# A change to a kernel

A Trainium2 kernel in Tile for eight cores. Each change is traced through the code before it is run; then its result is given, and at the end why.

## The inputs

From the reference program:

~~~python
kernel_name = 'mk_macaron_d1_jaxref_r4_24a286'
~~~

The reference program's inputs, by name, type and shape, before any split over the cores:

~~~text
L0_attn_x: bfloat16 [2, 2048, 256]
L0_attn_Wq: bfloat16 [256, 256]
L0_attn_bq: bfloat16 [256]
L0_attn_Wk: bfloat16 [256, 256]
L0_attn_bk: bfloat16 [256]
L0_attn_Wv: bfloat16 [256, 256]
L0_attn_bv: bfloat16 [256]
L0_attn_Wo: bfloat16 [256, 256]
L0_attn_bo: bfloat16 [256]
L0_ffn_gate_w: bfloat16 [16, 256]
L0_ffn_Wg: bfloat16 [16, 512, 256]
L0_ffn_Wu: bfloat16 [16, 512, 256]
L0_ffn_Wd: bfloat16 [16, 256, 512]
L0_ffn_Ws_g: bfloat16 [512, 256]
L0_ffn_Ws_u: bfloat16 [512, 256]
L0_ffn_Ws_d: bfloat16 [256, 512]
~~~

## The kernel

This version passes the check below. Parts that the changes do not touch are left out, as marked.

~~~python
import numpy as np
import ml_dtypes
import concourse.bass as bass
from concourse import mybir
from concourse.libnrt import (
    PhysicalAddress,
    get_dma_mask_from_physical,
    logical_to_physical_core_id,
)
from concourse.kernels.custom_comms.operand import DstId, remote_transfer
BF = mybir.dt.bfloat16
F32 = mybir.dt.float32
I32 = mybir.dt.int32
U32 = mybir.dt.uint32
U16 = mybir.dt.uint16
A = mybir.AluOpType
ACTF = mybir.ActivationFunctionType
AX = mybir.AxisListType
PSUM = bass.MemoryType.PSUM
P = 128
NT = 16
D = 256
FF = 512
T = 16
ITERS = 6
EPS = 1e-5
G4 = ("core_b", "hbm")
SAFE = 64.0
def input_shard_spec():
    return {
        "L0_attn_x": ("core_a", None, None),
        "L0_attn_Wq": (G4, None),
        "L0_attn_Wk": (G4, None),
        "L0_attn_Wv": (G4, None),
        "L0_attn_bq": (G4,),
        "L0_attn_bk": (G4,),
        "L0_ffn_Wg": (G4, None, None),
        "L0_ffn_Wu": (G4, None, None),
        "L0_ffn_Wd": (G4, None, None),
    }
def _consts():
# ... lines 42 to 48 left out
    f["iota16"] = np.tile(np.arange(16, dtype=np.float32), (P, 1))
# ... lines 50 to 55 left out
    sel = np.zeros((P, P), np.float32)
# ... lines 57 to 84 left out
    lq = np.zeros((P, 32))
    lk = np.zeros((P, 32))
# ... lines 87 to 95 left out
    return f, b, rope
def _pack(d, np_dt):
    off, cols, c = {}, [], 0
    for k, v in d.items():
        off[k] = (c, v.shape[1])
        cols.append(v)
        c += v.shape[1]
    return off, np.concatenate(cols, 1).astype(np_dt), c
NODE = 128
SYNC = mybir.DependencyInfo(mybir.DependencyClass.Sync, mybir.DependencyReason.DATA)
def _phys(lg, node_id):
    return logical_to_physical_core_id(lg, node_id, trn_type="TRN2")
def exchange(tc, sends, outs, expect, after=()):
    nc = tc.nc
    with tc.collective(
        replica_groups=[list(range(8))], shared_outs=outs, sems=2
    ) as cc:
        passed = cc.remote_sem_update_broadcast(cc.sems[1]).ins
        same = [_phys(l, 0) for l in range(NODE)] == [_phys(l, 1) for l in range(NODE)]
        for arm in tc.SwitchCoreId([mybir.EngineType.Pool], n=NODE if same else 4 * NODE):
            nid = arm.node_id_4 & 1
            ps = arm.pa.phys
            lg = next(l for l in range(NODE) if _phys(l, nid) == ps)
            me = lg % 8
            taken = 0
            trs = []
            for dst_rank, dst, src, n in sends(me):
                pd = _phys(lg - me + dst_rank, nid)
                free = get_dma_mask_from_physical(ps, pd) & ~taken
                mine = [e for e in range(16) if free >> e & 1][:n]
                assert len(mine) == n, (ps, pd, bin(free))
                m = sum(1 << e for e in mine)
                taken |= m
                pa = PhysicalAddress.from_phys(pd)
                trs.append(
                    remote_transfer(
                        dst_ids=[DstId(rid=pa.rid, pnc=pa.pnc)],
                        dma_engine_mask=m,
                        remote_sem=cc.sems[0].sem,
                        src=src,
                        dst=dst,
                    )
                )
            sent = cc.remote_dma_fused(trs)
            for i in after:
                tc.add_manual_dep(sent.ins, i.name, SYNC, reason="sends what these accumulate")
        cc.wait_inc(cc.sems[0], expect, acquire=outs)
        cc.wait_inc(cc.sems[1], passed.remote_sem_inc(), acquire=outs)
def kernel(tc, ins, outs):
    nc = tc.nc
    V, S, G, PE, SP = nc.vector, nc.scalar, nc.gpsimd, nc.tensor, nc.sync
# ... lines 147 to 158 left out
    with es:
        cst = es.enter_context(tc.tile_pool(name="cst", bufs=1))
        pers = es.enter_context(tc.tile_pool(name="pers", bufs=1))
        x_sb = pers.tile([P, NT, D], BF, name="x_sb", tag="rec")
        xv = x.rearrange("(j p) d -> p j d", p=P)
        SP.dma_start(out=x_sb[:, 0:8], in_=xv[:, 0:8])
        S.dma_start(out=x_sb[:, 8:16], in_=xv[:, 8:16])
        cb = cst.tile([P, bn], BF, name="cb")
        S.dma_start(out=cb[:], in_=bdram[:])
        g_sb = cst.tile([20, D], BF, name="g_sb")
        gw = ins["L0_ffn_gate_w"]
        SP.dma_start(out=g_sb[4:20], in_=gw[:])
        SP.dma_start(out=g_sb[0:4], in_=gw[bass.ds(own * 4, 4), :])
        cf = cst.tile([P, fn], F32, name="cf")
        SP.dma_start(out=cf[:], in_=fdram[:])
        x_own = pers.tile([P, 4, D], BF, name="x_own")
# ... lines 175 to 177 left out
        )
        def F(k):
            o, n = foff[k]
            return cf[:, o : o + n]
        def B(k):
            o, n = boff[k]
            return cb[:, o : o + n]
        ident = B("ident")
        ones = cst.tile([P, P], BF, name="ones")
        V.memset(ones[:], 1.0)
        wT = es.enter_context(tc.tile_pool(name="wT", bufs=1))
        sm = es.enter_context(tc.tile_pool(name="sm", bufs=2))
        work = es.enter_context(tc.tile_pool(name="work", bufs=2))
        wes = contextlib.ExitStack()
        wst = wes.enter_context(tc.tile_pool(name="wst", bufs=2))
        wsg = wst.tile([P, 4, D], BF, name="wsg", bufs=1)
        wsu = wst.tile([P, 4, D], BF, name="wsu", bufs=1)
        wsd = wst.tile([P, 2, FF], BF, name="wsd", bufs=1)
# ... lines 196 to 199 left out
        for e in range(4):
            a = wst.tile([P, 4, D], BF, name="wg", bufs=2)
            G.dma_start(out=a[:], in_=ins["L0_ffn_Wg"][e].rearrange("(f p) d -> p f d", p=P))
            b_ = wst.tile([P, 4, D], BF, name="wu", bufs=2)
            G.dma_start(out=b_[:], in_=ins["L0_ffn_Wu"][e].rearrange("(f p) d -> p f d", p=P))
            c_ = wst.tile([P, 2, FF], BF, name="wd", bufs=2)
            G.dma_start(out=c_[:], in_=ins["L0_ffn_Wd"][e].rearrange("(k p) f -> p k f", p=P))
            wge.append(a), wue.append(b_), wde.append(c_)
        wq_sb = wst.tile([64, 3, D], BF, name="wq_sb", bufs=1)
        for i, n in enumerate(("Wq", "Wk", "Wv")):
            SP.dma_start(out=wq_sb[:, i], in_=ins["L0_attn_" + n][:])
        bqk = wst.tile([64, 2], BF, name="bqk", bufs=1)
        SP.dma_start(out=bqk[:, 0:1], in_=ins["L0_attn_bq"][:].unsqueeze(1))
        SP.dma_start(out=bqk[:, 1:2], in_=ins["L0_attn_bk"][:].unsqueeze(1))
        bv_sb = wst.tile([P, 2], BF, name="bv_sb", bufs=1)
        SP.dma_start(out=bv_sb[:], in_=ins["L0_attn_bv"][:].rearrange("(k p) -> p k", p=P))
        bo_sb = wst.tile([1, D], BF, name="bo_sb", bufs=1)
        SP.dma_start(out=bo_sb[:], in_=ins["L0_attn_bo"][:].unsqueeze(0))
        wo_nat = wst.tile([P, 2, D], BF, name="wo_nat", bufs=1)
        SP.dma_start(out=wo_nat[:], in_=ins["L0_attn_Wo"][:].rearrange("(k p) i -> p k i", p=P))
        tab = [nc.dram_tensor(f"tab{i}", [2048, 264], U16) for i in range(2)]
        accd = [nc.dram_tensor(f"accd{i}", [2048, D], BF) for i in range(2)]
        zero = cst.tile([P, D], BF, name="zero")
# ... lines 223 to 227 left out
        wgT = wT.tile([P, 4, 2, FF], BF, name="wgT")
        wuT = wT.tile([P, 4, 2, FF], BF, name="wuT")
        wdT = wT.tile([P, 4, 4, D], BF, name="wdT")
        wsgT = wT.tile([P, 2, FF], BF, name="wsgT")
        wsuT = wT.tile([P, 2, FF], BF, name="wsuT")
        wsdT = wT.tile([P, 4, D], BF, name="wsdT")
        wqkT = wT.tile([P, 2, 2, P], BF, name="wqkT")
        wvT = wT.tile([P, 2, 64], BF, name="wvT")
        woT = wT.tile([P, 4, D], BF, name="woT")
        bqk_pad = wT.tile([P, 2], F32, name="bqk_pad")
        btot = wT.tile([1, D], BF, name="btot")
        gT = wT.tile([P, 2, 20], BF, name="gT")
        gTf = wT.tile([P, 2, 16], F32, name="gTf")
        gs = wT.tile([P, 20], F32, name="gs")
        def rstd_of(mv, n):
            ve = sm.tile([P, n], F32, name=f"ve{n}")
            G.tensor_scalar(out=ve[:], in0=mv[:, :, 1], scalar1=EPS, scalar2=None, op0=A.add)
            r = sm.tile([P, n], F32, name=f"rstd{n}")
            G.tensor_tensor(out=r[:], in0=ve[:], in1=F("mhalf")[:, :n], op=A.pow)
            return r
        def ln_stats(src, n):
            st = sm.tile([P, n, 6], F32, name=f"st{n}")
            mv = sm.tile([P, n, 2], F32, name=f"mv{n}")
            for j in range(n):
                V.bn_stats(out=st[:, j], in_=src[:, j])
                V.bn_aggr(out=mv[:, j], in_=st[:, j])
            r = rstd_of(mv, n)
            nm = sm.tile([P, n], F32, name=f"nm{n}")
            V.scalar_tensor_tensor(out=nm[:], in0=mv[:, :, 0], scalar=-1.0, in1=r[:], op0=A.mult, op1=A.mult)
            return mv, r, nm
        def transpose_w2(ps, src, dst, eng):
            t = ps.tile([P, 2, FF], BF, tag="tr", bufs=2, name="trt")
            for kd in range(2):
                for f in range(4):
                    PE.transpose(t[:, kd, f * P : f * P + P], src[:, f, kd * P : kd * P + P], ident)
            eng(dst, t[:])
        def transpose_wd(ps, src, dst, eng):
            t = ps.tile([P, 4, D], BF, tag="tr", bufs=2, name="trt")
            for f in range(4):
                for kd in range(2):
                    PE.transpose(t[:, f, kd * P : kd * P + P], src[:, kd, f * P : f * P + P], ident)
            eng(dst, t[:])
        def softmax16(lg, n, width, off):
            mx = sm.tile([P, n], F32, name=f"mx{n}")
            V.tensor_reduce(out=mx[:], in_=lg[:, :, off : off + 16], axis=AX.X, op=A.max)
            V.tensor_tensor(out=lg, in0=lg, in1=mx[:].unsqueeze(2).to_broadcast([P, n, width]), op=A.subtract)
            S.activation(out=lg, in_=lg, func=ACTF.Exp)
            sm_ = sm.tile([P, n], F32, name=f"sum{n}")
            V.tensor_reduce(out=sm_[:], in_=lg[:, :, off : off + 16], axis=AX.X, op=A.add)
            V.reciprocal(out=sm_[:], in_=sm_[:])
            V.tensor_tensor(out=lg, in0=lg, in1=sm_[:].unsqueeze(2).to_broadcast([P, n, width]), op=A.mult)
        def topk(ps, sc):
            thr = sm.tile([P, 4, T], F32, name="thr")
            lo = sm.tile([P, 4], F32, name="lo")
            V.tensor_copy(out=thr[:], in_=F("thr")[:, 0:T].unsqueeze(1).to_broadcast([P, 4, T]))
            for k in range(ITERS):
                cnt = ps.tile([P, 4 * T], F32, tag="e", bufs=2, name="cnt")
                cmp = work.tile([P, NT, 4, T], BF, name="cmp")
# ... lines 286 to 295 left out
                cand = sm.tile([P, 4, T], F32, name="cand")
# ... lines 297 to 300 left out
                lo = sm.tile([P, 4], F32, name="lo")
                V.tensor_reduce(out=lo[:], in_=cand[:], axis=AX.X, op=A.max)
                if k + 1 < ITERS:
                    thr = sm.tile([P, 4, T], F32, name="thr")
# ... lines 305 to 310 left out
            hi = sm.tile([P, 4], F32, name="hi")
            V.tensor_scalar(out=hi[:], in0=lo[:], scalar1=2.0 ** (-4 * ITERS), scalar2=None, op0=A.add)
            scv = sc.rearrange("p j e -> p e j")
            M = sm.tile([P, 4, 2, NT], BF, name="M")
            ge = sm.tile([P, 4, NT], BF, name="ge")
# ... lines 316 to 319 left out
            cs = ps.tile([P, 2, P], F32, tag="e", bufs=2, name="cs")
            PE.matmul(cs[:, 0], ones[:], mf, start=True, stop=True)
            PE.matmul(cs[:, 1], B("ut"), mf, start=True, stop=True)
            tot = sm.tile([P, P], F32, name="tot")
            V.tensor_copy(out=tot[:], in_=cs[:, 0])
            inc = sm.tile([P, P], F32, name="inc")
            V.tensor_tensor_scan(out=inc[:], data0=tot[:], data1=tot[:], initial=0.0, op0=A.add, op1=A.bypass)
            exc = sm.tile([P, 4, 2 * NT], F32, name="exc")
            ef = exc[:].rearrange("p e c -> p (e c)")
            V.tensor_tensor(out=ef, in0=inc[:], in1=tot[:], op=A.subtract)
            pw = sm.tile([P, 4, 2 * NT], F32, name="pw")
            V.tensor_tensor(out=pw[:], in0=exc[:], in1=exc[:, :, 0:1].to_broadcast([P, 4, 2 * NT]), op=A.subtract)
            pwf = pw[:].rearrange("p e c -> p (e c)")
            V.tensor_tensor(out=pwf, in0=pwf, in1=cs[:, 1], op=A.add)
            V.tensor_tensor(out=pwf, in0=pwf, in1=mf, op=A.mult)
            pos = sm.tile([P, 4, NT], F32, name="pos")
            V.tensor_tensor(out=pos[:], in0=pw[:, :, 0:NT], in1=pw[:, :, NT : 2 * NT], op=A.add)
            V.scalar_tensor_tensor(out=pos[:], in0=ge[:], scalar=-4096.0, in1=pos[:], op0=A.mult, op1=A.add)
            V.tensor_scalar(out=pos[:], in0=pos[:], scalar1=4096.0, scalar2=None, op0=A.add)
            return pos
        def route(ps, pos):
            pf = pos[:].rearrange("p e j -> p (e j)")
            pi = sm.tile([P, 64], I32, name="pi")
            V.tensor_copy(out=pi[:], in_=pf)
            hi = sm.tile([P, 64], I32, name="chi")
            lo = sm.tile([P, 64], I32, name="clo")
            V.tensor_scalar(out=hi[:], in0=pi[:], scalar1=4, scalar2=None, op0=A.logical_shift_right)
            V.tensor_scalar(out=lo[:], in0=pi[:], scalar1=15, scalar2=None, op0=A.bitwise_and)
            io = F("iota16").unsqueeze(1).to_broadcast([P, 64, 16])
            Ah = work.tile([P, 64, 16], BF, name="Ah", bufs=1)
            Bl = work.tile([P, 64, 2, 16], BF, name="Bl", bufs=1)
            V.tensor_tensor(out=Ah[:], in0=hi[:].unsqueeze(2).to_broadcast([P, 64, 16]), in1=io, op=A.is_equal)
            b0 = work.tile([P, 64, 16], BF, name="b0", bufs=1)
            V.tensor_tensor(out=b0[:], in0=lo[:].unsqueeze(2).to_broadcast([P, 64, 16]), in1=io, op=A.is_equal)
            V.tensor_scalar(out=Bl[:, :, 0], in0=b0[:], scalar1=F("pidx"), scalar2=None, op0=A.mult)
            for e in range(4):
                G.tensor_tensor(
                    out=Bl[:, 16 * e : 16 * e + 16, 1], in0=b0[:, 16 * e : 16 * e + 16],
                    in1=F("iota16").unsqueeze(2).to_broadcast([P, 16, 16]), op=A.mult,
                )
            t16 = ps.tile([16, 4, 32], F32, tag="e", bufs=2, name="t16")
            for e in range(4):
                for j in range(NT):
                    c = 16 * e + j
                    PE.matmul(t16[:, e], Ah[:, c], Bl[:, c].rearrange("p a b -> p (a b)"), start=(j == 0), stop=(j == NT - 1))
            t16s = sm.tile([16, 128], BF, name="t16s")
            V.tensor_copy(out=t16s[:], in_=t16[:].rearrange("p a b -> p (a b)"))
            sp = ps.tile([P, 2, 128], F32, tag="e", bufs=2, name="sp")
            so, _ = boff["spread"]
            for k in range(2):
                PE.matmul(sp[:, k], cb[0:16, so + k * P : so + k * P + P], t16s[:], start=True, stop=True)
            pr = sm.tile([P, 16, 16], F32, name="pr")
            V.tensor_tensor(
                out=pr[:], in0=sp[:].rearrange("p k (c b) -> p (k c) b", b=16),
                in1=F("maskm").unsqueeze(1).to_broadcast([P, 16, 16]), op=A.mult,
            )
            rr = sm.tile([P, 8, 2], F32, name="rr")
            V.tensor_reduce(out=rr[:].rearrange("p a b -> p (a b)"), in_=pr[:], axis=AX.X, op=A.add)
            idx = sm.tile([P, 2, 4], I32, name="idx")
            V.scalar_tensor_tensor(
                out=idx[:].rearrange("p k e -> p (k e)"), in0=rr[:, :, 1], scalar=128.0, in1=rr[:, :, 0], op0=A.mult, op1=A.add
            )
            return idx
        def ffn(ps, stage, sc, xoT, base, x2f=None):
            pos = topk(ps, sc)
            idx = route(ps, pos)
            xg = []
            for e in range(4):
                for k in range(2):
                    t = work.tile([P, 264], U16, name="xg", bufs=8)
                    G.indirect_dma_start(
                        out=t[:], out_offset=None, in_=tab[stage][:],
                        in_offset=bass.IndirectOffsetOnAxis(ap=idx[:, k, e : e + 1].bitcast(U32), axis=0),
                    )
                    xg.append(t)
            def glu(xT, wg, wu, n, hname):
                h = work.tile([P, 4, n], BF, name=hname, tag="h", bufs=2)
                step = 512 // n
                for f0 in range(0, 4, step):
                    gp = ps.tile([P, step, n], F32, tag="g", bufs=2, name="gp")
                    up = ps.tile([P, step, n], F32, tag="u", bufs=2, name="up")
# ... lines 401 to 407 left out
                    ga = work.tile([P, step, n], BF, name="ga", bufs=3)
                    S.activation(out=ga[:], in_=gp[:], func=ACTF.Gelu)
                    V.scalar_tensor_tensor(
                        out=h[:, f0 : f0 + step], in0=ga[:], scalar=0.5, in1=up[:], op0=A.mult, op1=A.mult
                    )
                return h
            hs = glu(xoT, wsgT, wsuT, 512, "hs")
            acc = pers.tile([P, 4, D], F32, name="acc")
            for a2 in range(2):
                o = ps.tile([P, 2, D], F32, tag="e", bufs=2, name="so")
                for a in range(2):
                    for f in range(4):
# ... lines 420 to 422 left out
                        )
                V.tensor_tensor(out=acc[:, 2 * a2 : 2 * a2 + 2], in0=o[:], in1=base[:, 2 * a2 : 2 * a2 + 2], op=A.add)
            scat = []
            for e in range(4):
                tp = ps.tile([P, 2, 256], BF, tag="tr", bufs=2, name="tp")
                for kd in range(2):
                    for k in range(2):
                        PE.transpose(tp[:, kd, k * P : k * P + P], xg[2 * e + k][:, kd * P : kd * P + P].bitcast(BF), ident)
                xgT = work.tile([P, 2, 256], BF, name="xgT")
                V.tensor_copy(out=xgT[:], in_=tp[:])
                h = glu(xgT, wgT[:, e], wuT[:, e], 256, "he")
                o = ps.tile([P, 2, D], F32, tag="e", bufs=2, name="eop")
# ... lines 435 to 437 left out
                for k in range(2):
                    w = xg[2 * e + k][:, 256:264].bitcast(F32)[:, e : e + 1]
                    eo = work.tile([P, D], BF, name="eo", bufs=4)
                    S.activation(out=eo[:], in_=o[:, k], func=ACTF.Copy, scale=w)
                    sd = G.indirect_dma_start(
                        out=accd[stage][:], out_offset=bass.IndirectOffsetOnAxis(ap=idx[:, k, e : e + 1].bitcast(U32), axis=0),
                        in_=eo[:], in_offset=None, compute_op=A.add,
                    ).ins
                    if k == 1:
                        tc.declare_no_dep(sd, scat[-1], reason="the two halves of one expert's slots hold different tokens")
                    for o_ in scat[2 * e - 2 : 2 * e] if e else []:
                        tc.add_manual_dep(sd, o_.name, SYNC, reason="accumulates after the previous expert")
                    scat.append(sd)
            rec = pers.tile([P, 4, 4, D], BF, name="rec", tag="rec")
            def sends(me):
                b0 = me - me % 4
                return [
                    (b0 + w, rec[:, me % 4], accd[stage][512 * w : 512 * w + 512, :].rearrange("(a p) d -> p a d", p=P), 4)
                    for w in range(4)
                ]
            exchange(tc, sends, [rec[:]], 16, scat[-2:])
            res = pers.tile([P, 4, D], F32, name="res")
            for a2 in range(2):
                o = ps.tile([P, 2, D], F32, tag="e", bufs=2, name="rs")
                for s in range(4):
                    PE.matmul(
                        o[:].rearrange("p a d -> p (a d)"), ident,
                        rec[:, s, 2 * a2 : 2 * a2 + 2].rearrange("p a d -> p (a d)"),
                        start=(s == 0), stop=(s == 3),
                    )
                V.tensor_tensor(out=res[:, 2 * a2 : 2 * a2 + 2], in0=o[:], in1=acc[:, 2 * a2 : 2 * a2 + 2], op=A.add)
            return res
        with tc.tile_pool(name="ps1", bufs=1, space=PSUM) as ps, tc.tile_pool(name="f1", bufs=1) as f1:
            g0 = ps.tile([P, 2, 20], BF, tag="tr", bufs=2, name="g0")
            for kd in range(2):
                PE.transpose(g0[:, kd], g_sb[:, kd * P : kd * P + P], ident[0:20, 0:20])
            V.tensor_copy(out=gT[:], in_=g0[:])
            V.tensor_copy(out=gTf[:], in_=g0[:, :, 4:20])
            g1 = ps.tile([P, 20], F32, tag="e", bufs=2, name="g1")
# ... lines 477 to 479 left out
            raw = ps.tile([P, NT, 20], F32, tag="e", bufs=2, name="raw")
            for q in range(4):
                t = ps.tile([P, 2, 512], BF, tag="tr", bufs=2, name="xt")
                for kd in range(2):
                    for j in range(4):
                        PE.transpose(t[:, kd, j * P : j * P + P], x_sb[:, 4 * q + j, kd * P : kd * P + P], ident)
                xT = work.tile([P, 2, 512], BF, name="xT")
                S.copy(out=xT[:], in_=t[:])
                for j in range(4):
                    for kd in range(2):
                        PE.matmul(raw[:, 4 * q + j], xT[:, kd, j * P : j * P + P], gT[:, kd], start=(kd == 0), stop=(kd == 1))
            mv, rs, nm = ln_stats(x_sb, NT)
            lg = f1.tile([P, NT, 20], F32, name="lg")
            V.tensor_tensor(
                out=lg[:], in0=nm[:].unsqueeze(2).to_broadcast([P, NT, 20]),
                in1=gs[:].unsqueeze(1).to_broadcast([P, NT, 20]), op=A.mult,
            )
            lr = f1.tile([P, NT, 20], F32, name="lr")
            V.tensor_tensor(out=lr[:], in0=raw[:], in1=rs[:].unsqueeze(2).to_broadcast([P, NT, 20]), op=A.mult)
            V.tensor_tensor(out=lg[:], in0=lg[:], in1=lr[:], op=A.add)
            softmax16(lg[:], NT, 20, 4)
            tabs = work.tile([P, NT, 264], U16, name="tabs", tag="st", bufs=1)
            V.tensor_copy(out=tabs[:, :, 256:264].bitcast(F32), in_=lg[:, :, 0:4])
            for j in range(NT):
                S.activation(
                    out=tabs[:, j, 0:256].bitcast(BF), in_=x_sb[:, j], func=ACTF.Identity, scale=rs[:, j : j + 1], bias=nm[:, j : j + 1]
                )
            SP.dma_start(out=tab[0][:].rearrange("(j p) c -> p j c", p=P), in_=tabs[:])
            mvo, rso, nmo = ln_stats(x_own, 4)
            xno = f1.tile([P, 4, D], BF, name="xno")
            for a in range(4):
                V.tensor_scalar(
                    out=xno[:, a], in0=x_own[:, a], scalar1=rso[:, a : a + 1], scalar2=nmo[:, a : a + 1], op0=A.mult, op1=A.add
                )
            t = ps.tile([P, 2, 512], BF, tag="tr", bufs=2, name="xt")
            for kd in range(2):
                for a in range(4):
                    PE.transpose(t[:, kd, a * P : a * P + P], xno[:, a, kd * P : kd * P + P], ident)
            xnoT = f1.tile([P, 2, 512], BF, name="xnoT")
            S.copy(out=xnoT[:], in_=t[:])
            sc_copy = lambda o, i: S.copy(out=o, in_=i)
            transpose_w2(ps, wsg, wsgT[:], sc_copy)
            transpose_w2(ps, wsu, wsuT[:], sc_copy)
# ... lines 523 to 528 left out
            for i in range(2):
                t = ps.tile([P, 2, P], F32, tag="e", bufs=2, name="wqp")
                for kd in range(2):
                    PE.matmul(t[:, kd], wq_sb[:, i, kd * P : kd * P + P], B("permq")[0:64], start=True, stop=True)
                S.copy(out=wqkT[:, i], in_=t[:])
            t = ps.tile([P, 2, 64], F32, tag="e", bufs=2, name="wvp")
            for kd in range(2):
                PE.matmul(t[:, kd], wq_sb[:, 2, kd * P : kd * P + P], ident[0:64, 0:64], start=True, stop=True)
            S.copy(out=wvT[:], in_=t[:])
            t = ps.tile([P, 2], F32, tag="e", bufs=2, name="bqp")
            PE.matmul(t[:], B("permq")[0:64], bqk[:], start=True, stop=True)
            V.tensor_copy(out=bqk_pad[:], in_=t[:])
            wop = wst.tile([P, 2, 16, 32], BF, name="wop", bufs=1)
            V.memset(wop[:], 0.0)
            V.tensor_copy(out=wop[:, :, :, 0:16], in_=wo_nat[:].rearrange("p k (h i) -> p k h i", i=16))
            for s in range(4):
                t = ps.tile([P, D], BF, tag="tr", bufs=2, name="wot")
                for k in range(2):
                    PE.transpose(t[:, k * P : k * P + P], wop[:, k, 4 * s : 4 * s + 4].rearrange("p h i -> p (h i)"), ident)
                S.copy(out=woT[:, s], in_=t[:])
            wnT = wst.tile([P, 2, D], BF, name="wnT", bufs=1)
            t = ps.tile([P, 2, D], BF, tag="tr", bufs=2, name="wnt")
            for ki in range(2):
                for ko in range(2):
                    PE.transpose(t[:, ki, ko * P : ko * P + P], wo_nat[:, ko, ki * P : ki * P + P], ident)
            S.copy(out=wnT[:], in_=t[:])
            t = ps.tile([1, D], F32, tag="e", bufs=2, name="btp")
            for ki in range(2):
                PE.matmul(t[:], bv_sb[:, ki : ki + 1], wnT[:, ki], start=(ki == 0), stop=(ki == 1))
            V.tensor_tensor(out=btot[:], in0=t[:], in1=bo_sb[:], op=A.add)
            mv1, rs1, nm1 = ln_stats(x1, 4)
            xn1 = f1.tile([P, 4, D], BF, name="xn1")
            for a in range(4):
                V.tensor_scalar(
                    out=xn1[:, a], in0=x1[:, a], scalar1=rs1[:, a : a + 1], scalar2=nm1[:, a : a + 1], op0=A.mult, op1=A.add
                )
            t = ps.tile([P, 2, 512], BF, tag="tr", bufs=2, name="xt")
            for kd in range(2):
                for a in range(4):
                    PE.transpose(t[:, kd, a * P : a * P + P], xn1[:, a, kd * P : kd * P + P], ident)
            xn1T = pers.tile([P, 2, 512], BF, name="xn1T")
            S.copy(out=xn1T[:], in_=t[:])
        wes.close()
        xall = pers.tile([P, 4, 2, 512], BF, name="xall", tag="part")
        exchange(
            tc,
            lambda me: [
                (me - me % 4 + w, xall[:, me % 4].rearrange("p k t -> p (k t)"), xn1T[:].rearrange("p k t -> p (k t)"), 4)
                for w in range(4)
            ],
            [xall[:]],
            16,
        )
        recy = pers.tile([P, 4, 512], BF, name="recy")
        with tc.tile_pool(name="at", bufs=1) as at:
            ropet = work.tile([P, 2048], F32, name="ropet", tag="st", bufs=1)
            for h in range(4):
                SP.dma_start(out=ropet[32 * h : 32 * h + 32], in_=rdram[:])
            Qt = at.tile([P, 2048], BF, name="Qt")
            Kt = at.tile([P, 2048], BF, name="Kt")
            Vt = at.tile([P, NT, 4, 32], BF, name="Vt")
            V.memset(Vt[:], 1.0)
            yT = at.tile([P, 4, 512], BF, name="yT")
            with tc.tile_pool(name="ps2", bufs=1, space=PSUM) as ps:
                for o in range(4):
                    for i, dst in ((0, Qt), (1, Kt)):
                        t = ps.tile([P, 512], F32, tag="qk", bufs=2, name="qk")
                        for kd in range(2):
                            PE.matmul(t[:], wqkT[:, i, kd], xall[:, o, kd], start=(kd == 0), stop=(kd == 1))
                        tr = at.tile([P, 512], BF, name="qkr", bufs=3)
                        V.scalar_tensor_tensor(
                            out=tr[:], in0=t[:], scalar=bqk_pad[:, i : i + 1], in1=ropet[:, o * 512 : o * 512 + 512],
                            op0=A.add, op1=A.mult,
                        )
                        t2 = ps.tile([P, 512], F32, tag="qk2", bufs=2, name="qk2")
                        PE.matmul(t2[:], B("msum"), tr[:], start=True, stop=True)
                        if i == 0:
                            S.copy(out=dst[:, o * 512 : o * 512 + 512], in_=t2[:])
                        else:
                            S.activation(
                                out=dst[:, o * 512 : o * 512 + 512], in_=t2[:], func=ACTF.Identity, bias=F("onesb"), scale=1.0
                            )
                    tv = ps.tile([P, 4, 64], F32, tag="v", bufs=2, name="tv")
                    for a in range(4):
                        for kd in range(2):
                            PE.matmul(tv[:, a], xall[:, o, kd, a * P : a * P + P], wvT[:, kd], start=(kd == 0), stop=(kd == 1))
                    V.tensor_copy(
                        out=Vt[:, 4 * o : 4 * o + 4, :, 0:16], in_=tv[:].rearrange("p a (h i) -> p a h i", i=16)
                    )
            with tc.tile_pool(name="ps3", bufs=1, space=PSUM) as ps:
                for Q in (3, 2, 1, 0):
                    items = []
                    nd = [(kt, h, 0) for kt in range(4 * Q) for h in range(4)]
                    for i in range(0, len(nd), 3):
                        items.append(nd[i : i + 3])
                    for i in range(4):
                        for hp in range(2):
                            items.append([(4 * Q + i, 2 * hp + hh, i * P) for hh in range(2)])
                    O = ps.tile([P, 512], F32, tag="O", bufs=2, name="O")
                    last = 4 * Q + 3
                    def emit_s(g):
                        t = ps.tile([P, 3, 512], F32, tag="S", bufs=2, name="St")
                        c0 = g[0][2]
                        for n, (kt, h, _) in enumerate(g):
                            PE.matmul(
                                t[:, n, c0:512], Kt[32 * h : 32 * h + 32, kt * P : kt * P + P],
                                Qt[32 * h : 32 * h + 32, Q * 512 + c0 : Q * 512 + 512], start=True, stop=True,
                            )
                        p = at.tile([P, 3, 512], BF, name="Pt", bufs=4)
                        S.activation(out=p[:, 0 : len(g), c0:512], in_=t[:, 0 : len(g), c0:512], func=ACTF.Exp, scale=0.25)
                        if g[0][0] >= 4 * Q:
                            V.tensor_tensor(
                                out=p[:, 0 : len(g), c0 : c0 + P], in0=p[:, 0 : len(g), c0 : c0 + P],
                                in1=B("tri").unsqueeze(1).to_broadcast([P, len(g), P]), op=A.mult,
                            )
                        return p
                    def emit_pv(g, p):
                        c0 = g[0][2]
                        for n, (kt, h, _) in enumerate(g):
                            PE.matmul(
                                O[32 * h : 32 * h + 32, c0:512], Vt[:, kt, h], p[:, n, c0:512],
                                start=(kt == 0), stop=(kt == last), skip_group_check=True,
                            )
                    prev = None
                    for g in items:
                        p = emit_s(g)
                        if prev is not None:
                            emit_pv(*prev)
                        prev = (g, p)
                    emit_pv(*prev)
                    os_ = at.tile([P, 512], F32, name="os_", bufs=1)
                    V.tensor_copy(out=os_[:], in_=O[:])
                    dn = ps.tile([P, 512], F32, tag="O", bufs=2, name="dn")
                    PE.matmul(dn[:], F("sel"), os_[:], start=True, stop=True)
                    rd = at.tile([P, 512], F32, name="rd", bufs=1)
                    V.reciprocal(out=rd[:], in_=dn[:])
                    V.tensor_tensor(out=yT[:, Q], in0=os_[:], in1=rd[:], op=A.mult)
            exchange(
                tc,
                lambda me: [(me - me % 4 + w, recy[:, me % 4], yT[:, w], 4) for w in range(4)],
                [recy[:]],
                16,
            )
        with tc.tile_pool(name="ps4", bufs=1, space=PSUM) as ps, tc.tile_pool(name="f2", bufs=1) as f2:
            x2 = pers.tile([P, 4, D], F32, name="x2")
            for a2 in range(2):
                o = ps.tile([P, 2, D], F32, tag="e", bufs=2, name="wo")
                for a in range(2):
                    for s in range(4):
                        PE.matmul(
                            o[:, a], recy[:, s, (2 * a2 + a) * P : (2 * a2 + a + 1) * P], woT[:, s], start=(s == 0), stop=False
                        )
                    PE.matmul(o[:, a], ones[0:1, :], btot[:], start=False, stop=True)
                V.tensor_tensor(out=x2[:, 2 * a2 : 2 * a2 + 2], in0=o[:], in1=x1[:, 2 * a2 : 2 * a2 + 2], op=A.add)
            mv2, rs2, nm2 = ln_stats(x2, 4)
            xn2 = f2.tile([P, 4, D], F32, name="xn2")
            for a in range(4):
                V.tensor_scalar(
                    out=xn2[:, a], in0=x2[:, a], scalar1=rs2[:, a : a + 1], scalar2=nm2[:, a : a + 1], op0=A.mult, op1=A.add
                )
            xn2b = pers.tile([P, 4, D], BF, name="xn2b")
            S.copy(out=xn2b[:], in_=xn2[:])
            xn2T = f2.tile([P, 2, 512], F32, name="xn2T")
            xn2Tb = f2.tile([P, 2, 512], BF, name="xn2Tb")
            for kd in range(2):
                t = ps.tile([P, 512], F32, tag="tr", bufs=2, name="x2t")
                for a in range(4):
                    PE.transpose(t[:, a * P : a * P + P], xn2[:, a, kd * P : kd * P + P], F("ident"))
                V.tensor_copy(out=xn2T[:, kd], in_=t[:])
                S.copy(out=xn2Tb[:, kd], in_=t[:])
            lp = ps.tile([P, 4, 16], F32, tag="e", bufs=2, name="lp")
            for a in range(4):
                for kd in range(2):
                    PE.matmul(lp[:, a], xn2T[:, kd, a * P : a * P + P], gTf[:, kd], start=(kd == 0), stop=(kd == 1))
            lg2 = f2.tile([P, 4, 16], F32, name="lg2")
            V.tensor_copy(out=lg2[:], in_=lp[:])
            softmax16(lg2[:], 4, 16, 0)
            scs = pers.tile([P, 4, 4, 4], F32, name="scs")
            V.tensor_copy(out=scs[:], in_=lg2[:].rearrange("p a (w e) -> p w a e", w=4))
            scr = pers.tile([P, 4, 4, 4], F32, name="scr")
            xr = pers.tile([P, 4, 4, D], BF, name="xr", tag="rec")
            def sends2(me):
                b0, o = me - me % 4, me % 4
                r = []
                for w in range(4):
                    r.append((b0 + w, scr[:, o].rearrange("p a e -> p (a e)"), scs[:, w].rearrange("p a e -> p (a e)"), 1))
                    r.append((b0 + w, xr[:, o].rearrange("p a d -> p (a d)"), xn2b[:].rearrange("p a d -> p (a d)"), 3))
                return r
            exchange(tc, sends2, [scr[:], xr[:]], 16)
            t2v = tab[1][:].rearrange("(j p) c -> p j c", p=P)
            SP.dma_start(out=t2v[:, :, 0:256], in_=xr[:].rearrange("p o a d -> p (o a) d").bitcast(U16))
            sc2 = f2.tile([P, NT, 4], F32, name="sc2")
            V.tensor_copy(out=sc2[:], in_=scr[:].rearrange("p o a e -> p (o a) e"))
            S.dma_start(out=t2v[:, :, 256:264], in_=sc2[:].bitcast(U16))
            y = ffn(ps, 1, sc2[:], xn2Tb[:], x2)
            yb = pers.tile([P, 4 * D], BF, name="yb")
            V.tensor_copy(out=yb[:], in_=y[:].rearrange("p a d -> p (a d)"))
            yall = work.tile([P, 8, 4 * D], BF, name="yall", tag="st", bufs=1)
            with tc.collective(replica_groups=[list(range(8))], shared_outs=[yall[:]], sems=1) as cc:
                (recv,) = cc.sems
                inc = cc.remote_dma_broadcast_einops(yall[:], yb[:], remote_sem=recv, repeat="R p f -> S p R f")
                cc.wait_inc(recv, inc, acquire=[yall[:]])
            ov = out.rearrange("(r a p) d -> p r a d", r=8, p=P)
            for i, eng in enumerate((SP, S)):
                for r in range(4 * i, 4 * i + 4):
                    eng.dma_start(out=ov[:, r], in_=yall[:, r].rearrange("p (a d) -> p a d", d=D))
~~~

## The check

Each version is built for the chip and then run in the instruction-level simulator with its race detector on. The run must end, and the outputs must be finite and agree with the reference within bounds. A version can fail by a data race, a semaphore race, a deadlock, NaN or inf, wrong values, a read of memory that it has not written, or a refusal by the build. The simulator fills memory that was never written with NaN and refuses most reads of bytes that still belong to an earlier tile. Tile gives a tile its slot at its first write; tiles of one tag take their slots in the order in which the code first writes them, while other ready work may be reordered; a deadlock over slots is found when the kernel is built.

## Change 1, to the kernel above

~~~diff
--- before.py
+++ after.py
@@ -589,80 +589,164 @@
             Vt = at.tile([P, NT, 4, 32], BF, name="Vt")
             V.memset(Vt[:], 1.0)
             yT = at.tile([P, 4, 512], BF, name="yT")
-            with tc.tile_pool(name="ps2", bufs=1, space=PSUM) as ps:
-                for o in range(4):
-                    for i, dst in ((0, Qt), (1, Kt)):
-                        t = ps.tile([P, 512], F32, tag="qk", bufs=2, name="qk")
-                        for kd in range(2):
-                            PE.matmul(t[:], wqkT[:, i, kd], xall[:, o, kd], start=(kd == 0), stop=(kd == 1))
-                        tr = at.tile([P, 512], BF, name="qkr", bufs=3)
-                        V.scalar_tensor_tensor(
-                            out=tr[:], in0=t[:], scalar=bqk_pad[:, i : i + 1], in1=ropet[:, o * 512 : o * 512 + 512],
-                            op0=A.add, op1=A.mult,
-                        )
-                        t2 = ps.tile([P, 512], F32, tag="qk2", bufs=2, name="qk2")
-                        PE.matmul(t2[:], B("msum"), tr[:], start=True, stop=True)
-                        if i == 0:
-                            S.copy(out=dst[:, o * 512 : o * 512 + 512], in_=t2[:])
+            def qkv(ps, o, wide):
+                tb = slice(o * 512, o * 512 + 512)
+                def bank(n):
+                    return ps.tile([P, 512], F32, tag="O", bufs=2, name=n)[:]
+                if wide:
+                    pj = ps.tile([P, 2, 512], F32, tag="S", bufs=3, name="pj")
+                    rt = ps.tile([P, 2, 512], F32, tag="S", bufs=3, name="rt")
+                for i, dst in ((0, Qt), (1, Kt)):
+                    t = pj[:, i] if wide else bank("pj1")
+                    for kd in range(2):
+                        PE.matmul(t, wqkT[:, i, kd], xall[:, o, kd], start=(kd == 0), stop=(kd == 1))
+                    tr = at.tile([P, 512], BF, name="qkr", bufs=3)
+                    V.scalar_tensor_tensor(
+                        out=tr[:], in0=t, scalar=bqk_pad[:, i : i + 1], in1=ropet[:, tb], op0=A.add, op1=A.mult,
+                    )
+                    t2 = rt[:, i] if wide else bank("rt1")
+                    PE.matmul(t2, B("msum"), tr[:], start=True, stop=True)
+                    if i == 1:
+                        V.tensor_scalar(out=dst[:, tb], in0=t2, scalar1=F("onesb"), scalar2=None, op0=A.add)
+                    elif wide:
+                        S.copy(out=dst[:, tb], in_=t2)
+                    else:
+                        V.tensor_copy(out=dst[:, tb], in_=t2)
+                tv = ps.tile([P, 4, 64], F32, tag="O", bufs=2, name="tv")
+                for a in range(4):
+                    for kd in range(2):
+                        PE.matmul(tv[:, a], xall[:, o, kd, a * P : a * P + P], wvT[:, kd], start=(kd == 0), stop=(kd == 1))
+                V.tensor_copy(
+                    out=Vt[:, 4 * o : 4 * o + 4, :, 0:16], in_=tv[:].rearrange("p a (h i) -> p a h i", i=16)
+                )
+            def groups_of(Q):
+                bk = [[(kt, h, 0, 0, 512)] for kt in range(4 * Q) for h in range(4)]
+                d = 4 * Q
+                bk += [[(d, h, 0, 0, 512)] for h in range(4)]
+                bk += [[(d + 1, h, 0, 128, 384), (d + 3, h, 384, 384, 128)] for h in range(4)]
+                bk += [[(d + 2, h, 0, 256, 256), (d + 2, h + 1, 256, 256, 256)] for h in (0, 2)]
+                return [bk[i : i + 2] for i in range(0, len(bk), 2)]
+            def attention(ps, order, before):
+                final = order[-1]
+                def emit_s(Q, g):
+                    t = ps.tile([P, 2, 512], F32, tag="S", bufs=3, name="St")
+                    for n, bank in enumerate(g):
+                        for kt, h, off, c0, w in bank:
+                            PE.matmul(
+                                t[:, n, off : off + w], Kt[32 * h : 32 * h + 32, kt * P : kt * P + P],
+                                Qt[32 * h : 32 * h + 32, Q * 512 + c0 : Q * 512 + c0 + w], start=True, stop=True,
+                            )
+                    p = at.tile([P, 2, 512], BF, name="Pt", bufs=6)
+                    S.activation(out=p[:], in_=t[:], func=ACTF.Exp, scale=0.25)
+                    if g[0][0][0] >= 4 * Q:
+                        tri = B("tri").unsqueeze(1).to_broadcast([P, 2, P])
+                        if len(g[0]) == 1:
+                            vs = [p[:, :, 0:P]]
+                        elif g[0][1][2] == 256:
+                            vs = [p[:, n].rearrange("p (a b) -> p a b", a=2)[:, :, 0:P] for n in range(2)]
                         else:
-                            S.activation(
-                                out=dst[:, o * 512 : o * 512 + 512], in_=t2[:], func=ACTF.Identity, bias=F("onesb"), scale=1.0
+                            vs = [p[:, :, off : off + P] for off in (0, 384)]
+                        for v in vs:
+                            V.tensor_tensor(out=v, in0=v, in1=tri, op=A.mult)
+                    return p
+                def norm(Q, O, c):
+                    w = c[1] - c[0]
+                    cs = slice(*c)
+                    dn = at.tile([P, w], F32, name=f"dn{w}", bufs=1)
+                    V.stream_shuffle(dn[:], O[:, cs], [16 + i % 16 for i in range(32)])
+                    rd = at.tile([P, w], F32, name=f"rd{w}", bufs=1)
+                    V.reciprocal(out=rd[:], in_=dn[:])
+                    V.tensor_tensor(out=yT[:, Q, cs], in0=O[:, cs], in1=rd[:], op=A.mult)
+                def emit_pv(Q, g, p, O, idx, total):
+                    for n, bank in enumerate(g):
+                        for kt, h, off, c0, w in bank:
+                            PE.matmul(
+                                O[32 * h : 32 * h + 32, c0 : c0 + w], Vt[:, kt, h], p[:, n, off : off + w],
+                                start=(kt == 0), stop=(kt == 4 * Q + 2), skip_group_check=True,
                             )
-                    tv = ps.tile([P, 4, 64], F32, tag="v", bufs=2, name="tv")
-                    for a in range(4):
-                        for kd in range(2):
-                            PE.matmul(tv[:, a], xall[:, o, kd, a * P : a * P + P], wvT[:, kd], start=(kd == 0), stop=(kd == 1))
-                    V.tensor_copy(
-                        out=Vt[:, 4 * o : 4 * o + 4, :, 0:16], in_=tv[:].rearrange("p a (h i) -> p a h i", i=16)
-                    )
+                    if idx == total - 1:
+                        if Q == final:
+                            norm(Q, O, (256, 512))
+                        else:
+                            norm(Q, O, (0, 512))
+                    elif Q == final and idx == total - 2:
+                        norm(Q, O, (0, 256))
+                todo = []
+                for Q in order:
+                    gs_ = groups_of(Q)
+                    O = ps.tile([P, 512], F32, tag="O", bufs=2, name="O")
+                    for n, g in enumerate(gs_):
+                        for f in before.get((Q, n), ()):
+                            f()
+                        todo.append((Q, g, emit_s(Q, g), O, n, len(gs_)))
+                        if len(todo) > 2:
+                            emit_pv(*todo.pop(0))
+                for t in todo:
+                    emit_pv(*t)
+            flag = at.tile([1, 1], I32, name="flag")
+            def guard(ps):
+                n2 = ps.tile([P, 512], F32, tag="O", bufs=2, name="n2")
+                for c in range(4):
+                    for t, w, i in ((Qt, "lq", 0), (Kt, "lk", 1)):
+                        sq = at.tile([P, 512], BF, name="sq", bufs=2)
+                        V.tensor_tensor(out=sq[:], in0=t[:, c * 512 : c * 512 + 512], in1=t[:, c * 512 : c * 512 + 512], op=A.mult)
+                        PE.matmul(n2[32 * c : 32 * c + 32], B(w), sq[:], start=(i == 0), stop=(i == 1), skip_group_check=True)
+                nm_ = at.tile([P, 1], F32, name="n2m")
+                V.tensor_reduce(out=nm_[:], in_=n2[:], axis=AX.X, op=A.max)
+                nt = ps.tile([1, P], F32, tag="O", bufs=2, name="n2t")
+                PE.transpose(nt[:], nm_[:], F("ident"))
+                n8 = at.tile([1, 32], F32, name="n8")
+                V.tensor_reduce(out=n8[:], in_=nt[:].rearrange("p (c k) -> p k c", c=4), axis=AX.X, op=A.max)
+                n4 = at.tile([1, 4], F32, name="n4")
+                V.tensor_tensor(out=n4[:], in0=n8[:, 0:4], in1=n8[:, 4:8], op=A.mult)
+                n1 = at.tile([1, 1], F32, name="n1")
+                V.tensor_reduce(out=n1[:], in_=n4[:], axis=AX.X, op=A.max)
+                V.tensor_scalar(out=flag[:], in0=n1[:], scalar1=(4.0 * SAFE) ** 2, scalar2=None, op0=A.is_gt)
+            def true_max():
+                with tc.tile_pool(name="psm", bufs=1, space=PSUM) as ps:
+                    red = at.tile([P, 64, 4], F32, name="red")
+                    V.memset(red[:], -1e30)
+                    for h in range(4):
+                        for qt in range(NT):
+                            for c in range(qt // 4 + 1):
+                                n = min(4, qt + 1 - 4 * c) * P
+                                t = ps.tile([P, 512], F32, tag="m", bufs=4, name="mt")
+                                PE.matmul(
+                                    t[:, 0:n], Qt[32 * h : 32 * h + 32, qt * P : qt * P + P],
+                                    Kt[32 * h : 32 * h + 32, c * 512 : c * 512 + n], start=True, stop=True,
+                                )
+                                if c == qt // 4:
+                                    V.scalar_tensor_tensor(
+                                        out=t[:, n - P : n], in0=B("ut"), scalar=-1e30, in1=t[:, n - P : n], op0=A.mult, op1=A.add
+                                    )
+                                V.tensor_reduce(out=red[:, 16 * h + qt, c : c + 1], in_=t[:, 0:n], axis=AX.X, op=A.max)
+                    mneg = at.tile([P, 64], F32, name="mneg")
+                    V.tensor_reduce(out=mneg[:], in_=red[:], axis=AX.X, op=A.max)
+                    V.tensor_scalar(out=mneg[:], in0=mneg[:], scalar1=-1.0, scalar2=None, op0=A.mult)
+                    for i in range(3):
+                        hb = at.tile([P, 64], BF, name="hb", bufs=1)
+                        V.tensor_copy(out=hb[:], in_=mneg[:])
+                        V.tensor_tensor(out=mneg[:], in0=mneg[:], in1=hb[:], op=A.subtract)
+                        t = ps.tile([64, P], BF, tag="m", bufs=4, name="mtt")
+                        PE.transpose(t[:], hb[:], ident)
+                        hs_ = at.tile([64, P], BF, name="hs_", bufs=1)
+                        V.tensor_copy(out=hs_[:], in_=t[:])
+                        for h in range(4):
+                            SP.dma_start(
+                                out=Qt[32 * h + 16 + i : 32 * h + 17 + i, :].rearrange("o (a b) -> o a b", a=NT), in_=hs_[16 * h : 16 * h + 16, :]
+                            )
             with tc.tile_pool(name="ps3", bufs=1, space=PSUM) as ps:
-                for Q in (3, 2, 1, 0):
-                    items = []
-                    nd = [(kt, h, 0) for kt in range(4 * Q) for h in range(4)]
-                    for i in range(0, len(nd), 3):
-                        items.append(nd[i : i + 3])
-                    for i in range(4):
-                        for hp in range(2):
-                            items.append([(4 * Q + i, 2 * hp + hh, i * P) for hh in range(2)])
-                    O = ps.tile([P, 512], F32, tag="O", bufs=2, name="O")
-                    last = 4 * Q + 3
-                    def emit_s(g):
-                        t = ps.tile([P, 3, 512], F32, tag="S", bufs=2, name="St")
-                        c0 = g[0][2]
-                        for n, (kt, h, _) in enumerate(g):
-                            PE.matmul(
-                                t[:, n, c0:512], Kt[32 * h : 32 * h + 32, kt * P : kt * P + P],
-                                Qt[32 * h : 32 * h + 32, Q * 512 + c0 : Q * 512 + 512], start=True, stop=True,
-                            )
-                        p = at.tile([P, 3, 512], BF, name="Pt", bufs=4)
-                        S.activation(out=p[:, 0 : len(g), c0:512], in_=t[:, 0 : len(g), c0:512], func=ACTF.Exp, scale=0.25)
-                        if g[0][0] >= 4 * Q:
-                            V.tensor_tensor(
-                                out=p[:, 0 : len(g), c0 : c0 + P], in0=p[:, 0 : len(g), c0 : c0 + P],
-                                in1=B("tri").unsqueeze(1).to_broadcast([P, len(g), P]), op=A.mult,
-                            )
-                        return p
-                    def emit_pv(g, p):
-                        c0 = g[0][2]
-                        for n, (kt, h, _) in enumerate(g):
-                            PE.matmul(
-                                O[32 * h : 32 * h + 32, c0:512], Vt[:, kt, h], p[:, n, c0:512],
-                                start=(kt == 0), stop=(kt == last), skip_group_check=True,
-                            )
-                    prev = None
-                    for g in items:
-                        p = emit_s(g)
-                        if prev is not None:
-                            emit_pv(*prev)
-                        prev = (g, p)
-                    emit_pv(*prev)
-                    os_ = at.tile([P, 512], F32, name="os_", bufs=1)
-                    V.tensor_copy(out=os_[:], in_=O[:])
-                    dn = ps.tile([P, 512], F32, tag="O", bufs=2, name="dn")
-                    PE.matmul(dn[:], F("sel"), os_[:], start=True, stop=True)
-                    rd = at.tile([P, 512], F32, name="rd", bufs=1)
-                    V.reciprocal(out=rd[:], in_=dn[:])
-                    V.tensor_tensor(out=yT[:, Q], in0=os_[:], in1=rd[:], op=A.mult)
+                qkv(ps, 0, True)
+                qkv(ps, 1, True)
+                attention(
+                    ps, (1, 0, 2, 3),
+                    {(1, 3): [lambda: qkv(ps, 2, False)], (1, 10): [lambda: qkv(ps, 3, False)], (2, 8): [lambda: guard(ps)]},
+                )
+            bad = nc.values_load(flag[0:1, 0:1], min_val=0, max_val=1)
+            with tc.If(bad):
+                true_max()
+                with tc.tile_pool(name="ps5", bufs=1, space=PSUM) as ps:
+                    attention(ps, (0, 1, 2, 3), {})
             exchange(
                 tc,
                 lambda me: [(me - me % 4 + w, recy[:, me % 4], yT[:, w], 4) for w in range(4)],
~~~

### Trace

1. The diff, hunk by hunk.
   - The `ps2` pool (tags `qk`, `qk2`, `v`) goes; its projections become `qkv(ps, o, wide)` on tags `S` and `O` of `ps3`.
   - `groups_of` replaces `items`: two banks per group, diagonal blocks packed.
   - `attention` replaces the `Q` loop: order (1, 0, 2, 3), `St` `[P, 2, 512]` with bufs=3, `Pt` with bufs=6, lag two.
   - `norm` uses `stream_shuffle` and drops `os_` and the matmul with `F("sel")`.
   - `guard`, `flag`, `values_load`, `tc.If`, `true_max` and a second `attention` in `ps5` are new.

2. PSUM room. `O` is 2 x 1 bank and `S` is 3 x 2 banks, so `ps3` holds 8 banks. `psm` has 4 one-bank slots and closes before `ps5` opens with 8. The sum is exactly full, and it fits.

3. Does the narrow `qkv` jam on `O`? At Q=1, n=2, `todo` reaches 3 and `emit_pv` makes the first write to O(1). The callback for (1, 3) runs after that. It needs `pj1`, `rt1`, `pj1`, `rt1`, `tv`, one at a time, in the other slot. Each is read by one Vector instruction before the next is written: `tr` reads `pj1`, and `msum` then needs `tr`. No chain waits on O(1) itself. For (1, 10) the state is the same, and Q=1 has 26/2 = 13 groups, so index 10 exists. For (2, 8), Q=2 has 42/2 = 21 groups; `n2` and then `nt` use the free slot while O(2) is open, and `nt` needs `nm_`, made by the read of `n2`. When Q changes, O(0) is first written after the last `emit_pv` and `norm` of Q=1. No slot cycle appears.

4. Are the operands written in time? Q=1 reads token blocks 0 and 1, written by the first two wide calls. Q=0 reads block 0. Q=2 needs block 2, written at (1, 3). Q=3 needs block 3, written at (1, 10). `guard` at (2, 8) squares all four chunks, all written by then. `Vt` columns 16:32 keep the 1.0 of the memset, and columns 0:16 come from `tv`. Every read has an earlier writer.

5. Group contents by hand. Q=0: banks `[(0,h,0,0,512)]` x 4, then `[(1,h,0,128,384),(3,h,384,384,128)]` x 4, then `[(2,0,0,256,256),(2,1,256,256,256)]` and the same for heads 2 and 3. Each bank sums to 512 columns, so `S.activation(out=p[:], in_=t[:])` reads no unwritten column. The non-diagonal list has 16Q banks, an even number, so no pair mixes kinds.

6. Masks. A full bank is masked at 0:128. The d+1/d+3 bank is masked at 0 and 384, the diagonal squares of q columns 128 and 384. The d+2 bank is masked at 0 and 256 by `rearrange("p (a b) -> p a b", a=2)[:, :, 0:P]`. The test `g[0][1][2] == 256` is true only for d+2, since d+1 carries 384. These match the causal triangle.

7. Accumulation into `O`. `start=(kt == 0)` comes first for each head and spans all 512 columns of its own 32-partition quadrant. The Trainium skill's PSUM page makes the cleared region the bank times the quadrants written, so the start of head 1 does not clear head 0. Every later piece adds. In the last group only kt = 4Q+2 runs, on columns 256:512, so `norm(Q, O, (0, 256))` at `total - 2` reads finished columns. The same bank is touched by Vector and TensorE there, and bank-level dependencies order those two engines.

8. Do the packed matmuls of `emit_s` share a bank safely? The operands are `Kt[32 * h : 32 * h + 32, ...]` and `Qt[32 * h : 32 * h + 32, ...]`, K=32, so the row tile is set by `h`. The outputs span 128 partitions. In the d+1/d+3 bank both entries carry the same `h`, hence one row tile. In the d+2 bank, head 0 writes `t[:, 0, 0:256]` and head 1 writes `t[:, 0, 256:512]`: row tiles 0 and 32, one 2 KiB bank, all four quadrants. The former code put heads at `t[:, n, c0:512]`, one bank each, so this sharing is new.

9. Does anything order those two? Both are on the TensorE queue with no semaphore between them; Tile gives two TensorE instructions queue order alone, and that does not cover different row tiles. The TensorE page of the Trainium skill has matmuls on distinct row groups starting about 4 ns apart, while 256 columns take over 100 ns, so they overlap. The PSUM page says different row tiles cannot access one PSUM bank at once, software must separate them, and measured runs raised a collision at four or more columns. Disjoint columns do not help. This is met first at the last group of Q=1 and again in every Q. Whether the simulator's detector models it between two TensorE writes is not shown by the code.

10. `O` and `n2` under the same question. The PV matmuls have K=128 and outputs at `32 * h`; the guard matmuls have K=128 and outputs at `32 * c`. These are column tiles on disjoint quadrants, which may share a bank.

11. `norm`. `stream_shuffle` takes one PSUM input, fp32, and gives each quadrant its rows 16..31 as denominators, which are the sums from the ones in `Vt`. `tensor_tensor` has one PSUM input, `O`, and SBUF `rd`. No second PSUM operand exists. The widths 512 and 256 get separate tags.

12. `guard` operands. `nt` is the fp32 transpose of `nm_` with `F("ident")`. `n8` takes the maximum over the four chunks. `flag` receives 0 or 1 as I32, within `max_val=1`. All 128 rows of `n2` are written, since M=32 fills each quadrant. The contents of `lq` and `lk` lie partly in left-out lines of `_consts`.

13. The `If` body. `red` is memset before its partial writes, and `mneg`, `hb` and `hs_` follow in dependency order. Each `mt` tile takes one row tile, in its own bank. The DMA to `Qt` row `32h+16+i` moves 16 x 128 values on both sides. Its `attention` repeats step 8. With ordinary scores the branch is skipped. How `tc.If` takes a bare value is not shown.

14. SBUF growth. `Pt` was 4 x 3 KiB and is 6 x 2 KiB, both 12 KiB. New dn/rd, `sq` and `red` add about 5 KiB net of `os_` and the old `rd`. The total cannot be formed from the printed lines.

15. Weighing. Slots, masks, accumulation and operands close. The open fault is step 9: two row tiles in one bank with nothing between them, on every schedule, because no semaphore can come from Tile there. The forecast is a PSUM bank conflict, with the doubt that the simulator may accept queue order for it, in which case the version would likely pass.

Verdict before the run: it fails with a data race (chance of passing: 46 in 100).

### Result

The version failed with a data race.

~~~text
concourse.bass_interp.WorkerRaceCondition: Worker process crashed during simulation: 1 (exit code 1), 2 (exit code 1), 3 (exit code 1), 4 (exit code 1), 5 (exit code 1), 6 (exit code 1), 7 (exit code 1), 8 (exit code 1)
Worker 1 raised bass_rust.PsumBankConflict: PSUM bank conflict (core 0): PE WRITE(St_2451) and the earlier PE WRITE(St_2451) both use PSUM bank 4, partitions 0-31, and nothing orders them: the earlier instruction is PE instruction #1266 and engine PE is only synchronized with PE instructions through #1242. PSUM collision: two Tensor Engine matmuls from different row tiles (stationary operands at SBUF partitions 0 and 32, tiling mode 32x128) write the same PSUM bank quadrant (partitions 0-127 and 0-127) without ordering. The PE array runs different row tiles of one tiling mode concurrently; on  [cut]
Prior Instruction I-2452 :  PE Matmult wait:S[Activation_88]>=78 out=[dt.float32@St_2451_set:[[1024, 128], [1, 256]]] in=[dt.bfloat16@Qt_2251_set+768:[[2048, 32], [1, 256]], dt.bfloat16@Kt_2252_set+768:[[2048, 32], [1, 128]]] start_tensor_calc=True stop_tensor_calc=True tile_size=(32, 128) tile_position=(0, 0) ldweights=False  layer=timed_kernel
Current Instruction I-2453 :  PE Matmult out=[dt.float32@St_2451_set+256:[[1024, 128], [1, 256]]] in=[dt.bfloat16@Qt_2251_set+66304:[[2048, 32], [1, 256]], dt.bfloat16@Kt_2252_set+66304:[[2048, 32], [1, 128]]] start_tensor_calc=True stop_tensor_calc=True tile_size=(32, 128) tile_position=(32, 0) ldweights=False  layer=timed_kernel
Prior Instruction Traceback:
File "kernel.py", line 741, in kernel
attention(
File "kernel.py", line 681, in attention
todo.append((Q, g, emit_s(Q, g), O, n, len(gs_)))
File "kernel.py", line 635, in emit_s
PE.matmul(
~~~

## Trying a fix

Steps 8 and 9 found this fault. Instructions I-2452 and I-2453 are the heads 0 and 1 of a d+2 bank: tile positions (0, 0) and (32, 0), both into `St_2451`, offsets 0 and 256, PSUM bank 4. Each row tile needs its own bank, and the Exp must then read only the columns written.

~~~diff
--- before.py
+++ after.py
@@ -625,5 +625,5 @@
                 bk += [[(d, h, 0, 0, 512)] for h in range(4)]
                 bk += [[(d + 1, h, 0, 128, 384), (d + 3, h, 384, 384, 128)] for h in range(4)]
-                bk += [[(d + 2, h, 0, 256, 256), (d + 2, h + 1, 256, 256, 256)] for h in (0, 2)]
+                bk += [[(d + 2, h, 0, 256, 256)] for h in range(4)]
                 return [bk[i : i + 2] for i in range(0, len(bk), 2)]
             def attention(ps, order, before):
@@ -638,11 +638,10 @@
                             )
                     p = at.tile([P, 2, 512], BF, name="Pt", bufs=6)
-                    S.activation(out=p[:], in_=t[:], func=ACTF.Exp, scale=0.25)
+                    used = sum(e[4] for e in g[0])
+                    S.activation(out=p[:, :, 0:used], in_=t[:, :, 0:used], func=ACTF.Exp, scale=0.25)
                     if g[0][0][0] >= 4 * Q:
                         tri = B("tri").unsqueeze(1).to_broadcast([P, 2, P])
                         if len(g[0]) == 1:
                             vs = [p[:, :, 0:P]]
-                        elif g[0][1][2] == 256:
-                            vs = [p[:, n].rearrange("p (a b) -> p a b", a=2)[:, :, 0:P] for n in range(2)]
                         else:
                             vs = [p[:, :, off : off + P] for off in (0, 384)]
~~~

Every `St` bank now holds one head, so one row tile. The bank count is 16Q + 12, still even, and no pair mixes kinds; Q=1 has 14 groups, so both callbacks still run. The last two groups touch only columns 256:512, so the early `norm` of 0:256 stays right. Exp covers 256 columns there, and the mask at 0:128 fits. PSUM space is unchanged. A fault in `guard`, `tc.If` or `norm`, hidden by the crash, remains the main risk. Chance of passing: 82 in 100.

The patched version passed the check.

The passing run confirms that one head per bank removes the collision; it was not run on a chip. The patch cures the fault. It gives up the two-head packing: each `Q` has one more group, and the d+2 banks stay half empty. `idx == total - 2` could now be `total - 3`, where columns 0:256 are already finished. The run did not test the removed `elif` alone.

## Why change 1 failed

The deciding rule stands in the message and in the Trainium skill's PSUM page: different row tiles of one tiling mode may not write one bank quadrant unordered, and disjoint columns do not help. Before the change each head's scores had a bank of their own, `t[:, n, c0:512]`.

A chip would meet the same fault: the PSUM page records error 1004 at four or more fp32 columns per matmul, and each writes 256 here. Not run on a chip.

The trace in hindsight. Step 8 found the pair and step 9 decided it; the result settles step 9's doubt whether the detector models two TensorE writes.

Step 9 also names the place: "met first at the last group of Q=1". At Q=1 the list has 16 + 4 + 4 + 2 = 26 banks, and the first d+2 bank is in group 12 of 0 to 12. The operand offset of 768 in `Kt` is key tile 6, which is d+2 at Q=1, so the place is right.

Step 12 rested on left-out `_consts` lines, step 13 on how `tc.If` takes a bare value, and step 14 on a space total that cannot be formed. The patched version built and ran, so the bare value is accepted and the space suffices. Nothing printed shows whether the run entered the `If` branch.

To carry over. When matmul outputs are packed into shared PSUM banks, list the stationary operand's start partition for each matmul in a bank; two different row tiles of one tiling mode that write the same quadrant there need ordering, even with disjoint columns.
